# A change to a kernel

A Trainium2 kernel in raw Bass. Each change is traced through the code before it is run; then its result is given, and at the end why.

## The inputs

From the reference program:

~~~python
kernel_name = 'mk_decoder_preln_d4_seqx_r4_610c40'
~~~

The reference program's inputs, by name, type and shape:

~~~text
x: float32 [8, 256, 256]
ctx_1024: float32 [8, 256, 256]
mask_Bx1xSxS2_ik0: int32 [8, 1, 256, 256]
mask_Bx1xS2_ik0: int32 [8, 1, 256]
mask_BxS2_bk1: bool [8, 256]
L0_attn_in_proj_w: float32 [4864, 256]
L0_attn_in_proj_b: float32 [4864]
L0_attn_conv_w: float32 [2304, 4]
L0_attn_dt_bias: float32 [32]
L0_attn_A_log: float32 [32]
L0_attn_L: float32 [32, 15]
L0_attn_D: float32 [32]
L0_attn_norm_w: float32 [2048]
L0_attn_out_proj_w: float32 [256, 2048]
L0_attn_out_proj_b: float32 [256]
L0_xattn_Wq: float32 [256, 256]
L0_xattn_bq: float32 [256]
L0_xattn_Wk: float32 [256, 256]
L0_xattn_bk: float32 [256]
L0_xattn_Wv: float32 [256, 256]
L0_xattn_bv: float32 [256]
L0_xattn_Wo: float32 [256, 256]
L0_xattn_bo: float32 [256]
L0_ffn_gate_w: float32 [8, 256]
L0_ffn_gate_b: float32 [8]
L0_ffn_w1: float32 [8, 256, 256]
L0_ffn_b1: float32 [8, 256]
L0_ffn_w3: float32 [8, 256, 256]
L0_ffn_b3: float32 [8, 256]
L0_ffn_w2: float32 [8, 256, 256]
L0_ffn_b2: float32 [8, 256]
L0_ffn_ws1: float32 [512, 256]
L0_ffn_bs1: float32 [512]
L0_ffn_ws3: float32 [512, 256]
L0_ffn_bs3: float32 [512]
L0_ffn_ws2: float32 [256, 512]
L0_ffn_bs2: float32 [256]
L1_attn_Wq: float32 [256, 256]
L1_attn_Wk: float32 [256, 256]
L1_attn_Wv: float32 [256, 256]
L1_attn_Wo: float32 [256, 256]
L1_attn_bo: float32 [256]
L1_attn_w: float32 [16]
L1_attn_v: float32 [16]
L1_xattn_Wv: float32 [256, 256]
L1_xattn_Wk: float32 [256, 256]
L1_xattn_Wq: float32 [256, 256]
L1_xattn_Wo: float32 [256, 256]
L1_xattn_bo: float32 [256]
L1_ffn_w_gate: float32 [768, 256]
L1_ffn_w_up: float32 [768, 256]
L1_ffn_w_down: float32 [256, 768]
L2_attn_A: float32 [64]
L2_attn_B: float32 [64, 256]
L2_attn_C: float32 [256, 64]
L2_attn_D: float32 [256]
L2_attn_log_dt: float32 [256]
L2_ffn_switch_w: float32 [256, 8]
L2_ffn_switch_b: float32 [8]
L2_ffn_w1: float32 [8, 256, 1024]
L2_ffn_b1: float32 [8, 1024]
L2_ffn_w2: float32 [8, 1024, 256]
L2_ffn_b2: float32 [8, 256]
L3_attn_Wq: float32 [256, 256]
L3_attn_bq: float32 [256]
L3_attn_Wk: float32 [256, 256]
L3_attn_bk: float32 [256]
L3_attn_Wv: float32 [256, 256]
L3_attn_bv: float32 [256]
L3_attn_gamma: float32 [256]
L3_attn_beta: float32 [256]
L3_xattn_Wq: float32 [256, 512]
L3_xattn_Wkv: float32 [256, 1024]
L3_xattn_Wo: float32 [512, 256]
L3_xattn_ln_x_g: float32 [256]
L3_xattn_ln_x_b: float32 [256]
L3_xattn_ln_l_g: float32 [256]
L3_xattn_ln_l_b: float32 [256]
L3_xattn_ln_o_g: float32 [256]
L3_xattn_ln_o_b: float32 [256]
L3_ffn_gate_w: float32 [8, 256]
L3_ffn_we_gate: float32 [8, 256, 256]
L3_ffn_we_up: float32 [8, 256, 256]
L3_ffn_we_down: float32 [8, 256, 256]
L3_ffn_ws_gate: float32 [512, 256]
L3_ffn_ws_up: float32 [512, 256]
L3_ffn_ws_down: float32 [256, 512]
~~~

## The kernel

This version passes the check below. Parts that the changes do not touch are left out, as marked.

~~~python
from contextlib import ExitStack
import math
import numpy as np
import concourse.bass as bass
from concourse import mybir
P = 128
B, T, D = 8, 256, 256
N = B * T
NT = N // P
KD = D // P
TB = T // P
BLK = 512
NBLK = N // BLK
# ... lines 14 to 19 left out
ALU = mybir.AluOpType
AX = mybir.AxisListType
# ... lines 22 to 27 stand in the diff
    def __call__(self, name):
        if name not in self.by_name:
            self.by_name[name] = self.ctx.enter_context(self.nc.semaphore(f"{self.tag}_{name}"))
        return self.by_name[name]
    def clear(self):
        for s in self.by_name.values():
            self.nc.sync.sem_clear(s)
        self.nc.all_engine_barrier()
    def close(self):
        self.ctx.close()
class Ring:
    def __init__(self, sig, name, bufs):
        self.filled, self.emptied, self.bufs = sig(name + "_filled"), sig(name + "_emptied"), bufs
        self.n_in = self.n_out = 0
    def claim(self, eng):
        if self.n_in >= len(self.bufs):
            eng.wait_ge(self.emptied, self.n_in - len(self.bufs) + 1)
        self.n_in += 1
        return self.bufs[(self.n_in - 1) % len(self.bufs)]
    def fill(self, ins):
        ins.then_inc(self.filled, 1)
    def take(self, eng):
        self.n_out += 1
        eng.wait_ge(self.filled, self.n_out)
        return self.bufs[(self.n_out - 1) % len(self.bufs)]
    def empty(self, ins):
        ins.then_inc(self.emptied, 1)
class Chain:
    def __init__(self, eng, sem):
        self.eng, self.sem, self.n = eng, sem, 0
    def link(self, ins):
        self.n += 1
        ins.then_inc(self.sem, 1)
        self.eng.wait_ge(self.sem, self.n)
class Core:
    def __init__(self, nc, ctx, dram):
        self.nc, self.dram = nc, dram
        sb = lambda name, shape, dt=F32: ctx.enter_context(nc.sbuf_tensor(name, shape, dt))
# ... lines 66 to 68 left out
        self.xT = sb("x_feat", [P, KD, N])
        self.ident = sb("ident", [P, P])
        self.scattered = ctx.enter_context(nc.semaphore("rows_scattered"))
        self.returned = [ctx.enter_context(nc.semaphore(f"rows_returned{i}")) for i in range(4)]
        self.n_scattered, self.n_returned = 0, [0] * 4
        self.context_to_turn = False
# ... lines 75 to 80 stand in the diff
    def load(self, tag, pairs):
        nc, sig = self.nc, Signals(self.nc, tag)
        with nc.Block() as block:
            @block.sync
            def _(sp):
                for dst, src in pairs[0::2]:
                    sp.dma_start(dst, src).then_inc(sig("loaded_sp"), 16)
                sp.wait_ge(sig("loaded_sp"), 16 * len(pairs[0::2]))
            @block.scalar
            def _(act):
                for dst, src in pairs[1::2]:
                    act.dma_start(dst, src).then_inc(sig("loaded_act"), 16)
                if len(pairs) > 1:
                    act.wait_ge(sig("loaded_act"), 16 * len(pairs[1::2]))
# ... lines 95 to 98 left out
    sig = Signals(nc, tag)
# ... lines 100 to 102 left out
        def _(pe):
            for n in range(NBLK):
                for k in range(KD):
                    bank = ring.claim(pe)
                    for j in range(4):
                        last = nc.tensor.transpose(bank[:, j * P:(j + 1) * P], src[:, 4 * n + j, k * P:(k + 1) * P], c.ident[:])
                    ring.fill(last)
        @block.scalar
        def _(act):
            for n in range(NBLK):
                for k in range(KD):
                    bank = ring.take(act)
                    ring.empty(nc.scalar.activation(dstT[:, k, n * BLK:(n + 1) * BLK], bank[:], ACT.Copy))
    sig.clear()
    sig.close()
def normalise(c, tag, src, dst=None, dstT=None, gain=None, shift=None, eps=1e-5, loads=(), also=None, twice=False, gain_load=None):
    nc = c.nc
    sig = Signals(nc, tag)
    with ExitStack() as stack:
        sb = c.tiles(stack, tag)
        stats = sb("stats", [P, NT, 6])
        mv = sb("mv", [P, NT, 2])
        rstd = sb("rstd", [P, NT, 3])
        floor = sb("floor", [P, 1])
        var_scale, var_floor = (1.0 + eps, eps * eps) if twice else (1.0, eps)
        xs = None if dst is not None else [sb(f"xs{i}", [P, 4, D]) for i in range(2)]
# ... lines 129 to 131 left out
            def _(sp):
                if gain is not None:
                    sp.dma_start(*gain_load).then_inc(sig("gain"), 16)
                for to, come_from in loads:
                    sp.dma_start(to, come_from).then_inc(sig("loaded"), 16)
                if loads:
                    sp.wait_ge(sig("loaded"), 16 * len(loads))
# ... lines 139 to 180 left out
                def root(n):
                    ts = slice(4 * n, 4 * n + 4)
                    act.wait_ge(sig("mean_var"), n + 1)
                    nc.scalar.activation(rstd[:, ts, 1], mv[:, ts, 1], ACT.Ln, bias=floor[:, 0:1], scale=var_scale).then_inc(sig("log_var"), 1)
                    act.wait_ge(sig("log_var"), n + 1)
                    nc.scalar.activation(rstd[:, ts, 2], rstd[:, ts, 1], ACT.Exp, scale=-0.5).then_inc(sig("rstd"), 1)
# ... lines 187 to 215 left out
def routed(c, tag, top, F, gated, biases, renorm=False, capacity=None, shared=0, context=None):
    nc, w = c.nc, c.dram
    R, M, KINDS, SM = 8, F // P, 1 + gated, shared // P
    S = top * NT + R - 1
# ... lines 220 to 223 left out
    with ExitStack() as stack:
        sb = c.tiles(stack, tag)
        xn = sb("xn", [P, top, NT, W1])
        row_ids, spare_ids = sb("row_ids", [P, top, NT]), sb("spare_ids", [P, S])
        stats, mv, rstd = sb("stats", [P, NT, 6]), sb("mv", [P, NT, 2]), sb("rstd", [P, NT, 3])
# ... lines 229 to 231 left out
        ones = sb("ones", [P, R])
# ... lines 233 to 236 left out
        n_tiles, upto, before = sb("n_tiles", [P, R]), sb("upto", [P, R]), sb("before", [P, R])
# ... lines 238 to 244 left out
        xs = [sb(f"xs{i}", [P, W1]) for i in range(NX)]
# ... lines 246 to 269 left out
        sig = Signals(nc, tag)
# ... lines 271 to 283 left out
        with nc.Block() as block:
# ... lines 285 to 354 left out
                def turn(s):
                    pe.wait_ge(sig(f"xs{s % NX}"), 16 * (s // NX + 1))
                    bank = t_ring.claim(pe)
                    for k in range(KD):
                        last = nc.tensor.transpose(bank[:, k * P:(k + 1) * P], xs[s % NX][:, k * P:(k + 1) * P], c.ident[:])
                    t_ring.fill(last)
# ... lines 361 to 472 left out
                def root(n):
                    act.wait_ge(sig("var_eps"), n + 1)
                    a(rstd[:, 4 * n:4 * n + 4, 1], rstd[:, 4 * n:4 * n + 4, 0], ACT.Sqrt).then_inc(sig("std"), 1)
# ... lines 476 to 607 left out
            def _(dve):
# ... lines 609 to 728 left out
                for s in range(S + 1):
# ... lines 730 to 746 left out
                    if s:
# ... lines 748 to 753 left out
                        if biases:
                            ins = v.tensor_tensor(ys[j % 4][:], bank, down_b(j % NW), ALU.add)
# ... lines 756 to 793 left out
        sb = c.tiles(stack, tag + "_n")
        stats, mv, rstd, floor = sb("stats", [P, NT, 6]), sb("mv", [P, NT, 2]), sb("rstd", [P, NT, 2]), sb("floor", [P, 1])
        xs = [sb(f"xs{i}", [P, 4, D]) for i in range(2)]
        sig = Signals(nc, tag + "_n")
# ... lines 798 to 802 left out
            def _(sp):
                for to, come_from in first:
                    sp.dma_start(to, come_from).then_inc(sig("decay_consts"), 16)
                for to, come_from in pairs:
                    sp.dma_start(to, come_from).then_inc(sig("loaded"), 16)
                sp.wait_ge(sig("loaded"), 16 * len(pairs))
# ... lines 809 to 863 left out
            def _(pe):
                for n in range(NBLK):
                    pe.wait_ge(sig("normed"), n + 1)
                    for k in range(KD):
                        for j in range(4):
                            last = nc.tensor.transpose(c.banks[2 * n + k][:, j * P:(j + 1) * P], xs[n % 2][:, j, k * P:(k + 1) * P], c.ident[:])
                        last.then_inc(sig("transposed"), 1)
# ... lines 871 to 873 left out
                def root(n):
                    ts = slice(4 * n, 4 * n + 4)
                    act.wait_ge(sig("mean_var"), n + 1)
                    a(rstd[:, ts, 0], mv[:, ts, 1], ACT.Ln, bias=floor[:, 0:1]).then_inc(sig("log_var"), 1)
                    act.wait_ge(sig("log_var"), n + 1)
                    a(rstd[:, ts, 1], rstd[:, ts, 0], ACT.Exp, scale=-0.5).then_inc(sig("rstd"), 1)
# ... lines 880 to 914 left out
def softmax_attention(c, tag, H, rows, MQ, KT, DV, kind, scale, norm=None):
# ... lines 916 to 920 left out
    HT = P // DS
# ... lines 922 to 928 left out
    n, S = len(items), len(items[0][1])
    W = sum(nk for _, _, nk in items[0][1])
    PER_ROW = n // G
    LA, NP, NPT, NSB, RLAG = (2, 12, 8, 8, 4) if twins == 2 else (2, 6, 4, 4, 3)
    total, steps = ROWS * n, ROWS * n // G
# ... lines 934 to 941 left out
    turned = [(kind_, 0, i) for kind_, i in in_order if kind_ != "k"]
# ... lines 943 to 947 left out
    with ExitStack() as stack:
        sb = c.tiles(stack, tag)
# ... lines 950 to 959 left out
        bias = [sb(f"bias{i}", [P, TB if kind == "pairs" else 1, NK]) for i in range(2)]
# ... lines 961 to 977 left out
            stats, mv, rstd = sb("stats", [P, TB, 6]), sb("mv", [P, TB, 2]), sb("rstd", [P, TB, 3])
# ... lines 979 to 993 left out
                def _(pool):
                    for v_ in v:
                        nc.gpsimd.memset(v_[:], 0.0)
                    for e in range(twins):
                        for other in range(twins):
                            nc.gpsimd.memset(summing[:, e, other * DV:(other + 1) * DV], 1.0 if other == e else 0.0)
            sig.clear()
            sig.close()
        sig = Signals(nc, tag)
        with nc.Block() as block:
# ... lines 1004 to 1036 left out
                def claim(key):
                    i = turn_index[key]
                    if i >= 2:
                        pe.wait_ge(t_emptied(turned[i - 2]), n_emptied[turned[i - 2]])
                    return t_bank(key)
# ... lines 1042 to 1158 left out
                def take(key):
                    act.wait_ge(t_filled, turn_index[key] + 1)
                    return t_bank(key)
# ... lines 1162 to 1182 left out
                def root(r):
                    if kind == "latent":
                        act.wait_ge(sig("var_eps"), r + 1)
                        nc.scalar.activation(rstd[:, :, 1], rstd[:, :, 0], ACT.Ln).then_inc(sig("log_var"), 1)
                        act.wait_ge(sig("log_var"), r + 1)
                        nc.scalar.activation(rstd[:, :, 2], rstd[:, :, 1], ACT.Exp, scale=-0.5).then_inc(sig("std"), 1)
# ... lines 1189 to 1243 left out
            def _(dve):
# ... lines 1245 to 1252 left out
                        vec.tensor_scalar(b_[:], m_[:], 0.0, -1e20, ALU.is_equal, ALU.mult).then_inc(sig("bias"), 1)
# ... lines 1254 to 1257 left out
                        vec.tensor_scalar(b_[:, :, 0:T], b_[:, :, 0:T], 3e38, None, ALU.mult).then_inc(sig("bias"), 1)
# ... lines 1259 to 1275 left out
                def scale_mask(g):
# ... lines 1277 to 1281 left out
                    if causal:
                        ins = vec.scalar_tensor_tensor(out=s[:], in0=bank[:, 0:W], scalar=1e-18, in1=rhat[:, items[i][0], :],
# ... lines 1284 to 1335 left out
                    vec.tensor_tensor(xr, xr, y[:], ALU.add).then_inc(sig("added"), 1)
# ... lines 1337 to 1389 left out
        sb = c.tiles(stack, "L2x")
        xb, cb, v = ([sb(f"{n}{i}", [P, TB, D]) for i in range(k)] for n, k in (("xb", 3), ("cb", 2), ("v", 3)))
        mask = [sb(f"mask{i}", [P, T], I32) for i in range(2)]
        bias = [sb(f"bias{i}", [P, T]) for i in range(2)]
# ... lines 1394 to 1396 left out
        sig = Signals(nc, "L2x")
# ... lines 1398 to 1406 left out
                def _(sp):
                    for r in range(ROWS):
                        if r >= 2:
                            sp.wait_ge(sig("bias"), r - 1)
                        sp.dma_start(mask[r % 2][:], w["mask_keys"][row_of(r)].to_broadcast([P, T])).then_inc(sig(f"mask{r % 2}"), 16)
# ... lines 1412 to 1471 left out
                        vec.tensor_tensor(xr, xr, y[i % 2][:], ALU.add).then_inc(sig("added"), 1)
# ... lines 1473 to 1478 left out
                            vec.tensor_scalar(bias[r % 2][:], mask[r % 2][:], -16e9, None, ALU.mult).then_inc(sig("bias"), 1)
# ... lines 1480 to 1496 left out
        sb = c.tiles(stack, "L3xn")
# ... lines 1498 to 1501 left out
def layer1_ffn(c):
    nc, w = c.nc, c.dram
    I = 768
    MI = I // P
# ... lines 1506 to 1510 left out
    with ExitStack() as stack:
        sb = c.tiles(stack, "L1f")
# ... lines 1513 to 1524 left out
        def scale_of(ch, vec, t, factor=None):
# ... lines 1526 to 1537 left out
        def clip(ch, vec, a, low=True):
# ... lines 1539 to 1541 left out
        sig = Signals(nc, "L1f")
        with nc.Block() as block:
# ... lines 1544 to 1551 left out
                def turn(n):
                    pe.wait_ge(sig("dequantised"), ORDER.index(n) + 1)
                    for i, o0, o1 in pieces(n):
                        bank = turned.claim(pe)
                        for o in range(o0, o1):
                            last = nc.tensor.transpose(bank[:, (o - o0) * P:(o - o0 + 1) * P], nat[n][:, o, i * P:(i + 1) * P], c.ident[:])
                        turned.fill(last)
# ... lines 1559 to 1635 left out
            def _(pool):
                for i, n in enumerate(("x", "gate", "up", "mix", "out")):
                    pool.wait_ge(sig("maxima"), i + 1)
                    nc.gpsimd.partition_all_reduce(s[n][:, 0:1], s[n][:, 0:1], P, bass.bass_isa.ReduceOp.max).then_inc(sig("reduced"), 1)
            @block.vector
            def _(dve):
# ... lines 1642 to 1701 left out
                vec.tensor_reduce(s["mix"][:, 0:1], mx[:, 0, :], AX.X, ALU.max).then_inc(sig("maxima"), 1)
                dve.wait_ge(sig("reduced"), 3)
                scale_of(ch, vec, s["up"])
                vec.sem_inc(sig("scale_up"), 1)
# ... lines 1706 to 1709 left out
                vec.sem_inc(sig("scale_mix"), 1)
# ... lines 1711 to 1720 left out
                vec.tensor_reduce(s["out"][:, 0:1], mx[:, 1, :], AX.X, ALU.max).then_inc(sig("maxima"), 1)
                dve.wait_ge(sig("reduced"), 5)
                scale_of(ch, vec, s["out"], factor=s["up"][:, 0:1])
                vec.sem_inc(sig("scale_out"), 1)
                def add(q):
                    dve.wait_ge(sig("y"), q + 1)
                    xs = c.x[:, 2 * q:2 * q + 2, :].rearrange("p t d -> p (t d)")
                    vec.scalar_tensor_tensor(out=xs, in0=c.banks[q % 6][:], scalar=s["out"][:, 1:2], in1=xs,
                                             op0=ALU.mult, op1=ALU.add).then_inc(sig("y_added"), 1)
                for q in range(N // OUT):
                    dve.wait_ge(sig("out_rounded"), q + 1)
                    clip(ch, vec, gate[:, :, q * OUT:(q + 1) * OUT])
                    vec.sem_inc(sig("out_q"), 1)
# ... lines 1734 to 1736 left out
                    add(q)
# ... lines 1738 to 1879 stand in the diff
    nc, w = c.nc, c.dram
    H, DH = 16, 16
    SHIFT = 0.21
    with ExitStack() as stack:
        sb = c.tiles(stack, "L3a")
        xn = sb("xn", [P, NT, D])
# ... lines 1886 to 1888 left out
        ones, diag = sb("ones", [P, P]), sb("blockdiag", [P, P])
# ... lines 1890 to 1894 left out
        row = lambda n: w[n].rearrange("(a n) -> a n", a=1)
# ... lines 1896 to 1899 left out
        sig = Signals(nc, "L3a")
        with nc.Block() as block:
            qk_banks, v_bank, sum_bank, turned_bank, kv_bank, out_bank = c.banks[0:2], c.banks[2], c.banks[3], c.banks[4], c.banks[5], c.banks[6]
            @block.tensor
            def _(pe):
                mm = nc.tensor.matmul
                def project(r):
                    x = lambda k, t: c.xT[:, k, r * T + t * P:r * T + (t + 1) * P]
                    for t in range(TB):
# ... lines 1909 to 1912 left out
                        mm(qk_banks[t][:], ones[0:1, :], bqk[0:1, :], start=False, stop=True).then_inc(sig("qk"), 1)
# ... lines 1914 to 1986 left out
            def _(dve):
# ... lines 1988 to 2016 left out
                def residual(r):
                    res, z, stats, mv, rstd = res_r[r % 2], z_r[r % 2], stats_r[r % 2], mv_r[r % 2], rstd_r[r % 2]
# ... lines 2019 to 2031 left out
                def finish(r):
                    res, mv, rstd = res_r[r % 2], mv_r[r % 2], rstd_r[r % 2]
# ... lines 2034 to 2055 left out
def layer0_xattn(c):
    nc, w = c.nc, c.dram
    H, DH, G = 16, 16, 4
    STEPS = H // G
    with ExitStack() as stack:
        sb = c.tiles(stack, "L0x")
# ... lines 2062 to 2065 left out
        ones, twin = sb("ones", [P, P]), sb("twin", [P, 2])
# ... lines 2067 to 2071 left out
        eq, rq, ek, rk = sb("eq", [P, KD, T]), sb("rq", [P, KD, T]), sb("ek", [P, TB, D]), sb("rk", [P, TB, D])
        den = [sb(f"den{i}", [P, KD, T]) for i in range(2)]
# ... lines 2074 to 2085 stand in the diff
                    nc.gpsimd.memset(k2_[:], 0.0)
            @block.vector
            def _(dve):
# ... lines 2089 to 2094 stand in the diff
            with nc.Block() as block:
                s_ring = Ring(sig, "s", c.banks[0:G])
                acc = c.banks[4:6]
                a_ring, d_ring = Ring(sig, "a", [c.banks[6]]), Ring(sig, "d", [c.banks[7]])
# ... lines 2099 to 2107 stand in the diff
                            for kd in range(KD):
                                last = mm(bank[:, m * T:(m + 1) * T], weights[:, kd, m * P:(m + 1) * P], src[r % 2][:, kd, :],
                                          start=(kd == 0), stop=(kd == KD - 1))
                        ring.fill(last)
# ... lines 2112 to 2128 left out
                    def scores(u):
                        r, gi = divmod(u, STEPS)
# ... lines 2131 to 2140 left out
                    def weigh(u):
                        r, gi = divmod(u, STEPS)
# ... lines 2143 to 2146 left out
                        pe.wait_ge(s_ring.emptied, (u + 1) * G)
# ... lines 2148 to 2159 left out
                    for u in range(total + 1):
                        r, gi = divmod(u, STEPS)
# ... lines 2162 to 2173 left out
                        if gi == 2 and r + 1 < ROWS:
                            pe.wait_ge(sig("sliced"), 2 * (r + 2))
                            features(r + 1, a_ring, wq, xb)
# ... lines 2177 to 2182 stand in the diff
                def _(act):
                    a = nc.scalar.activation
                    def cut(r):
                        a(xb[r % 2][:], c.xT[:, :, bass.ts(row_of(r), T)], ACT.Copy).then_inc(sig("sliced"), 1)
                        a(cb[r % 2][:], c.ctxT[:, :, bass.ts(row_of(r), T)], ACT.Copy).then_inc(sig("sliced"), 1)
                    cut(0)
                    cut(1)
                    for r in range(ROWS):
# ... lines 2191 to 2193 left out
                        for m in range(KD):
                            part = bank[:, m * T:(m + 1) * T]
# ... lines 2196 to 2198 left out
                        act.wait_ge(a_ring.emptied, a_ring.n_out)
                        a(eq[:], eq[:], ACT.Exp, scale=-1.0).then_inc(sig("exp_q"), 1)
# ... lines 2201 to 2203 left out
                        for m in range(KD):
                            for e in range(2):
                                last = a(v[r % 2][:, e, m, :], bank[:, m * T:(m + 1) * T], ACT.Identity, bias=bvt[:, e, m:m + 1], scale=twin[:, e:e + 1])
                        a_ring.empty(last)
                        act.wait_ge(a_ring.emptied, a_ring.n_out)
                        act.sem_inc(sig("v"), 1)
                        act.wait_ge(sig("k_min"), r + 1)
# ... lines 2211 to 2216 stand in the diff
                    def keys(r):
                        pool.wait_ge(sig("exp_q"), r + 1)
                        tt(q[r % 2][:], rq[:], eq[:], ALU.add).then_inc(sig("q"), 1)
                        pool.wait_ge(sig("k"), r + 1)
                        for e in range(2):
# ... lines 2222 to 2229 stand in the diff
                    wide = lambda a: a[:].unsqueeze(1).to_broadcast([P, TB, D])
                    by_token = lambda bank: bank[:].rearrange("p (t d) -> p t d", t=TB)
                    flat = lambda a: a[:].rearrange("p t d -> p (t d)")
                    def raw_keys(r):
                        bank = d_ring.take(dve)
                        d_ring.empty(vec.tensor_tensor(rk[:], by_token(bank), wide(bk), ALU.add))
                        dve.wait_ge(d_ring.emptied, d_ring.n_out)
# ... lines 2237 to 2241 left out
                    def divide(r):
                        dve.wait_ge(sig("inverse"), KD * (r + 1))
                        dve.wait_ge(sig("weighted"), STEPS * (r + 1))
                        for t in range(TB):
                            ts = slice(t * P, (t + 1) * P)
                            vec.tensor_tensor(cT[:, :, ts], acc[t][:, 0:D].rearrange("p (m t) -> p m t", m=KD), den[r % 2][:, :, ts],
                                              ALU.mult).then_inc(sig("cT"), 1)
                    def denominators(r):
                        bank, d = d_ring.take(dve), den[r % 2]
                        d_ring.empty(vec.tensor_tensor(d[:], q[r % 2][:], bank[:].rearrange("p (m t) -> p m t", m=KD), ALU.mult))
                        dve.wait_ge(d_ring.emptied, d_ring.n_out)
# ... lines 2253 to 2257 left out
                    def add(r):
                        bank = d_ring.take(dve)
                        if r:
                            dve.wait_ge(sig("added"), r)
                        d_ring.empty(vec.tensor_tensor(y[:], by_token(bank), wide(bo), ALU.add))
                        dve.wait_ge(d_ring.emptied, d_ring.n_out)
                        xr = c.x[:, bass.ts(row_of(r), TB), :]
                        vec.tensor_tensor(xr, xr, y[:], ALU.add).then_inc(sig("added"), 1)
                    def masks(u):
                        if u >= 2:
                            dve.wait_ge(sig("weighted"), u - 1)
# ... lines 2269 to 2274 stand in the diff
                        r, gi = divmod(u, STEPS)
                        if gi == 3 and r + 1 < ROWS:
                            raw_keys(r + 1)
                        masks(u)
                        if gi == 0:
                            if r:
                                divide(r - 1)
# ... lines 2282 to 2287 stand in the diff
                            keys(r + 1)
                    divide(ROWS - 1)
                    add(ROWS - 1)
            sig.clear()
        sig.close()
def layer0_attn(c):
# ... lines 2294 to 2297 left out
    NPX, NPH = MX // 2, H // 2
# ... lines 2299 to 2326 left out
    order = [key for s in steps for key in items_at(s)]
# ... lines 2328 to 2331 left out
    with ExitStack() as stack:
        sb = c.tiles(stack, "L0a")
# ... lines 2334 to 2342 left out
        ones, tiny = near[:, 1, :], sb("tiny", [P, 1])
        row = lambda n: w[n].rearrange("(a n) -> a n", a=1)
# ... lines 2345 to 2355 left out
        pre, sp = sb("pre", [P, 2, MH, T]), sb("sp", [P, 2, MH, T])
# ... lines 2357 to 2364 left out
        ex = [sb(f"ex{i}", [P, 2, T]) for i in range(3)]
        xs = [sb(f"xs{i}", [P, TB, T]) for i in range(2)]
# ... lines 2367 to 2371 left out
        stats, mv, rstd = sb("stats", [P, NT, 6]), sb("mv", [P, NT, 2]), sb("rstd", [P, NT, 3])
        normed = lambda n, j: xs[j // 2][:, j % 2, :] if n == 3 else (yzT if n == 1 else zT)[:, j, :]
        sig = Signals(nc, "L0a")
# ... lines 2375 to 2418 left out
                def claim(key):
                    i = index[key]
                    if i >= 3:
                        taken(pe, order[i - 3])
                    return bank_of(key)
# ... lines 2424 to 2451 left out
                def turn(rho, p):
                    bank = claim(("XT", rho, p))
                    pe.wait_ge(sig("silu"), chunk(rho, p) + 1)
                    for t in range(TB):
                        for j in range(2):
                            last = tp(bank[:, t * T + j * P:t * T + (j + 1) * P], xf[chunk(rho, p) % 4][:, j, t * P:(t + 1) * P], c.ident[:])
                    last.then_inc(sig("misc"), 1)
# ... lines 2459 to 2562 left out
                def empty(ins, key):
                    ins.then_inc(emptied_by(key), 1)
# ... lines 2565 to 2759 left out
                def empty(ins, key):
                    ins.then_inc(emptied_by(key), 1)
# ... lines 2762 to 2963 left out
def pack(inputs):
# ... lines 2965 to 2979 left out
    spread = lambda v: np.broadcast_to(v[:, None, :], (v.shape[0], P, v.shape[1]))
# ... lines 2981 to 2999 left out
def pack_attention(i, a, rows, cols, tr):
# ... lines 3001 to 3017 left out
    a["L3x_ln"] = np.stack([cols(i[f"L3_xattn_ln_{n}"]) for n in ("l_g", "l_b", "x_g", "x_b")], 1)
# ... lines 3019 to 3021 left out
        a[f"L1f_{n}"] = i[f"L1_ffn_w_{n}"].reshape(o // P, P, k).transpose(1, 0, 2)
    a["L2a_c"] = i["L2_attn_C"].reshape(KD, P, 64).transpose(1, 0, 2)
    a["L2a_b"] = i["L2_attn_B"].T.reshape(KD, P, 64).transpose(1, 0, 2)
    a["L2a_a"], a["L2a_d"], a["L2a_ldt"] = i["L2_attn_A"], cols(i["L2_attn_D"]), cols(i["L2_attn_log_dt"])
    a["iota64"] = np.broadcast_to(np.arange(64, dtype=np.float32), (P, 64))
    a["L3a_wqk"] = rows(np.concatenate([i["L3_attn_Wq"].T, i["L3_attn_Wk"].T], 1))
    a["L3a_wv"], a["L3a_bv"] = rows(i["L3_attn_Wv"].T), i["L3_attn_bv"]
    a["L3a_bqk"] = np.concatenate([i["L3_attn_bq"], i["L3_attn_bk"]])
    a["L3a_gamma"], a["L3a_beta"] = i["L3_attn_gamma"], i["L3_attn_beta"]
    freq = (1.0 / 10000.0 ** (np.arange(0, D, 2, dtype=np.float32) / D)).astype(np.float32)
    ang = np.arange(T, dtype=np.float32)[:, None] * freq
    paired = lambda e, o: np.stack([e, o], -1).reshape(TB, P, D).transpose(1, 0, 2).astype(np.float32)
# ... lines 3034 to 3042 left out
    order = np.concatenate([np.arange(4096, 4352), np.arange(2048, 4096)])
# ... lines 3044 to 3056 left out
    for k in range(7):
        for j in range(P >> (k + 1)):
            start, half = j << (k + 1), 1 << k
# ... lines 3060 to 3082 left out
        sig = Signals(nc, "last")
        with nc.Block() as block:
            @block.sync
            def _(sp):
                sp.dma_start(out, c.x[:]).then_inc(sig("stored"), 16)
                sp.wait_ge(sig("stored"), 16)
# ... lines 3089 to 3094 left out
    dram = {k: nc.dram_tensor(f"in_{k}", v.shape, mybir.dt.from_np(v.dtype), kind="ExternalInput").ap()
            for k, v in arrays.items()}
# ... lines 3097 to 3101 left out
~~~

## The check

Each version is built for the chip and then run in the instruction-level simulator with its race detector on. The run must end, and the outputs must be finite and agree with the reference within bounds. A version can fail by a data race, a semaphore race, a deadlock, NaN or inf, wrong values, a read of memory that it has not written, or a refusal by the build. The simulator fills memory that was never written with NaN and refuses most reads of bytes that still belong to an earlier tile.

## Change 1, to the kernel above

~~~diff
--- before.py
+++ after.py
@@ -22,6 +22,7 @@
 ROWS = 8
 SPARE = (2 * NT + 7) * P
 ROUND = 12582912.0
+TAPS, TAP_GROUPS = 64, 4
 class Signals:
     def __init__(self, nc, tag):
         self.nc, self.tag, self.ctx, self.by_name = nc, tag, ExitStack(), {}
@@ -75,6 +76,7 @@
         self.kv_rows = nc.dram_tensor("context_keys_values", [B, P, 2 * KD * BLK], F32).ap()
         self.xs_rows = nc.dram_tensor("rows_by_expert", [(2 * NT + 7) * P, D + 1], F32).ap()
         self.ys_rows = nc.dram_tensor("rows_by_token", [SPARE + 2 * N, D], F32).ap()
+        self.tap_rows = nc.dram_tensor("conv_taps", [TAP_GROUPS, 3 * TAPS, D // TAP_GROUPS], F32).ap()
         self.banks = [ctx.enter_context(nc.psum_tensor(f"bank{i}", [P, BLK], F32)) for i in range(8)]
     def tiles(self, stack, tag):
         return lambda name, shape, dt=F32: stack.enter_context(self.nc.sbuf_tensor(f"{tag}_{name}", shape, dt))
@@ -1738,142 +1740,96 @@
         sig.clear()
         sig.close()
 def layer2_attn(c):
-    nc, w = c.nc, c.dram
-    L, S = 64, 64
-    HL, HT = L // 2, T // 2
-    START = (L - 1) // 2
-    EDGE = HL // 2
-    C_PE = 9
+    nc = c.nc
+    L, W = TAPS, D // TAP_GROUPS
+    PER_BANK = BLK // NT
+    xn = c.xT[:].rearrange("p k n -> p (k n)").rearrange("p (t d) -> p t d", d=D)
     with ExitStack() as stack:
         sb = c.tiles(stack, "L2a")
-        taps, hs = sb("taps", [P, KD, L]), sb("hs", [P, KD, HL])
-        half = [sb(f"half{i}", [P, KD, B, HT + 2 * EDGE]) for i in range(3)]
-        h_of = lambda i, k, j: taps[:, k, 2 * j + i:2 * j + i + 1] if i < 2 else hs[:, k, j:j + 1]
-        with ExitStack() as inner:
-            sw = c.tiles(inner, "L2a")
-            cm, bm = sw("cm", [P, KD, S]), sw("bm", [P, KD, S])
-            am, dvec, ldt = sw("am", [P, S]), sw("dvec", [P, KD]), sw("ldt", [P, KD])
-            power, ones = sw("power", [P, L]), sw("ones", [P, P])
-            la = sw("la", [P, L, S])
-            ex = [sw(f"ex{k}", [P, L, S]) for k in range(KD)]
-            normalise(c, "n2a", c.x, dstT=c.xT, loads=[(cm[:], w["L2a_c"]), (bm[:], w["L2a_b"]), (dvec[:], w["L2a_d"]), (ldt[:], w["L2a_ldt"]),
-                              (power[:], w["iota64"]), (ones[:], w["tri_strict_ones"][:, 1, :]), (am[:], w["L2a_a"].rearrange("(a n) -> a n", a=1).to_broadcast([P, S]))])
-            sig = Signals(nc, "L2a_k")
-            with nc.Block() as block:
-                @block.gpsimd
-                def _(pool):
-                    for h in half:
-                        nc.gpsimd.memset(h[:, :, :, 0:EDGE], 0.0)
-                        nc.gpsimd.memset(h[:, :, :, EDGE + HT:], 0.0)
-                @block.tensor
-                def _(pe):
-                    for k in range(KD):
-                        last = nc.tensor.matmul(c.banks[0][:, 0:S], ones[:], cm[:, k, :], start=(k == 0), stop=(k == KD - 1))
-                    last.then_inc(sig("c_sum"), 1)
-                @block.vector
-                def _(dve):
-                    ch = Chain(dve, sig("dve_chain"))
-                    vec = nc.vector
-                    vec.tensor_tensor(la[:], power[:].unsqueeze(2).to_broadcast([P, L, S]),
-                                      am[:].unsqueeze(1).to_broadcast([P, L, S]), ALU.mult).then_inc(sig("exponents"), 1)
-                    dve.wait_ge(sig("c_sum"), 1)
-                    ch.link(vec.tensor_tensor(cm[:], c.banks[0][:, 0:S].unsqueeze(1).to_broadcast([P, KD, S]), bm[:], ALU.mult))
-                    dve.wait_ge(sig("parted"), 2)
-                    vec.tensor_tensor(half[2][:, :, :, EDGE:EDGE + HT], half[0][:, :, :, EDGE:EDGE + HT], half[1][:, :, :, EDGE:EDGE + HT], ALU.add)
-                    for k in range(KD):
-                        dve.wait_ge(sig("powers"), k + 1)
-                        ch.link(vec.tensor_tensor(ex[k][:], ex[k][:], cm[:, k, :].unsqueeze(1).to_broadcast([P, L, S]), ALU.mult))
-                        ch.link(vec.tensor_reduce(taps[:, k, :], ex[k][:], AX.X, ALU.add))
-                    ch.link(vec.tensor_tensor(taps[:, :, START], taps[:, :, START], dvec[:], ALU.add))
-                    by_phase = taps[:].rearrange("p k (j i) -> p k j i", i=2)
-                    vec.tensor_tensor(hs[:], by_phase[:, :, :, 0], by_phase[:, :, :, 1], ALU.add)
-                @block.scalar
-                def _(act):
-                    for i in range(2):
-                        for k in range(KD):
-                            last = nc.scalar.activation(half[i][:, k, :, EDGE:EDGE + HT],
-                                                        c.xT[:, k, :].rearrange("p (b t i) -> p b t i", b=B, i=2)[:, :, :, i], ACT.Copy)
-                        last.then_inc(sig("parted"), 1)
-                    nc.scalar.activation(ldt[:], ldt[:], ACT.Exp).then_inc(sig("dt"), 1)
-                    act.wait_ge(sig("dt"), 1)
-                    act.wait_ge(sig("exponents"), 1)
-                    for k in range(KD):
-                        nc.scalar.activation(ex[k][:], la[:], ACT.Exp, scale=ldt[:, k:k + 1]).then_inc(sig("powers"), 1)
-            sig.clear()
-            sig.close()
-        even = [sb(f"even{k}", [P, B, HT + 1]) for k in range(KD)]
-        both = [sb(f"both{k}", [P, B, HT]) for k in range(KD)]
-        y = [sb(f"y{k}", [P, B, T]) for k in range(KD)]
-        diag = sb("diag", [P, KD, HL + C_PE, P])
-        ON_PE = [(1, j) for j in range(HL)] + [(2, j) for j in range(C_PE)]
+        band = [sb(f"band{g}", [P, L, W]) for g in range(TAP_GROUPS)]
+        moved = sb("moved", [P, B, TB + 1, D])
+        stats, mv, rstd, floor = sb("stats", [P, NT, 6]), sb("mv", [P, NT, 2]), sb("rstd", [P, NT, 2]), sb("floor", [P, 1])
+        low, high = slice(0, P // 2), slice(P // 2, P)
         sig = Signals(nc, "L2a")
         with nc.Block() as block:
-            moved = lambda i, k, j: half[i][:, k, :, HL - 1 - j:HL - 1 - j + HT + (i == 0)]
-            odd_banks = lambda k: c.banks[4 * k:4 * k + 2]
-            both_banks = lambda k: c.banks[4 * k + 2:4 * k + 4]
+            @block.sync
+            def _(sp):
+                rows = c.tap_rows.tensor
+                for g in range(TAP_GROUPS):
+                    sp.dma_start(band[g][:].rearrange("p t d -> p (t d)"),
+                                 bass.AP(rows, (g * 3 * L + P - 1) * W, [[-W, P], [1, L * W]])).then_inc(sig(f"band{g}"), 16)
+                for g in range(TAP_GROUPS):
+                    sp.wait_ge(sig(f"band{g}"), 16)
+            @block.gpsimd
+            def _(pool):
+                nc.gpsimd.memset(moved[low, :, 0, :], 0.0).then_inc(sig("edges"), 1)
+                nc.gpsimd.memset(moved[high, :, TB, :], 0.0).then_inc(sig("edges"), 1)
+            @block.vector
+            def _(dve):
+                vec = nc.vector
+                ch = Chain(dve, sig("dve_chain"))
+                vec.memset(floor[:], 1e-5).then_inc(sig("floor"), 1)
+                for n in range(NBLK + 1):
+                    if n < NBLK:
+                        for t in range(4 * n, 4 * n + 4):
+                            last = vec.bn_stats(stats[:, t, :], c.x[:, t, :])
+                        ch.link(last)
+                        for t in range(4 * n, 4 * n + 4):
+                            last = vec.bn_aggr(mv[:, t, :], stats[:, t, :])
+                        last.then_inc(sig("mean_var"), 1)
+                    if n:
+                        dve.wait_ge(sig("rstd"), n)
+                        for t in range(4 * n - 4, 4 * n):
+                            last = vec.tensor_scalar(xn[:, t, :], c.x[:, t, :], mv[:, t, 0:1], rstd[:, t, 1:2], ALU.subtract, ALU.mult)
+                        last.then_inc(sig("normed"), 1)
+                dve.wait_ge(sig("normed"), NBLK)
+                for q in range(8):
+                    dve.wait_ge(sig("convolved"), q + 1)
+                    xs = c.x[:, :, q * PER_BANK:(q + 1) * PER_BANK]
+                    vec.tensor_tensor(xs, xs, c.banks[q][:].rearrange("p (d t) -> p t d", t=NT), ALU.add)
             @block.scalar
             def _(act):
-                for k in range(KD):
-                    for n, (i, j) in enumerate(ON_PE):
-                        nc.scalar.activation(diag[:, k, n, :], c.ident[:], ACT.Copy, scale=h_of(i, k, j)).then_inc(sig("diagonal"), 1)
+                a = nc.scalar.activation
+                def root(n):
+                    ts = slice(4 * n, 4 * n + 4)
+                    act.wait_ge(sig("mean_var"), n + 1)
+                    a(rstd[:, ts, 0], mv[:, ts, 1], ACT.Ln, bias=floor[:, 0:1]).then_inc(sig("log_var"), 1)
+                    act.wait_ge(sig("log_var"), n + 1)
+                    a(rstd[:, ts, 1], rstd[:, ts, 0], ACT.Exp, scale=-0.5).then_inc(sig("rstd"), 1)
+                def move(n):
+                    act.wait_ge(sig("normed"), n + 1)
+                    rows = slice(4 * n // TB, (4 * n + 4) // TB)
+                    by_row = xn[:, 4 * n:4 * n + 4, :].rearrange("p (b t) d -> p b t d", t=TB)
+                    a(moved[high, rows, 0:TB, :], by_row[low], ACT.Copy).then_inc(sig("moved"), 1)
+                    a(moved[low, rows, 1:TB + 1, :], by_row[high], ACT.Copy).then_inc(sig("moved"), 1)
+                nc.scalar.preload_act_table_set("natural_log_exp_and_others")
+                act.wait_ge(sig("floor"), 1)
+                root(0)
+                root(1)
+                for n in range(NBLK):
+                    if 2 <= n + 1 < NBLK:
+                        root(n + 1)
+                    move(n)
             @block.tensor
             def _(pe):
-                def turn(k):
-                    pe.wait_ge(sig("joined"), k + 1)
-                    for q in range(4):
-                        for a in range(4):
-                            t = 4 * q + a
-                            last = nc.tensor.transpose(c.banks[q][:, a * P:(a + 1) * P], y[k][:, t // TB, t % TB * P:(t % TB + 1) * P], c.ident[:])
-                        last.then_inc(sig("turned"), 1)
-                for k in range(KD):
-                    for n, (i, j) in enumerate(ON_PE):
-                        pe.wait_ge(sig("diagonal"), k * len(ON_PE) + n + 1)
-                        for q in range(2):
-                            last = nc.tensor.matmul((odd_banks(k) if i == 1 else both_banks(k))[q][:], diag[:, k, n, :],
-                                                    moved(i, k, j)[:, q * 4:(q + 1) * 4, :],
-                                                    start=(j == 0), stop=(j == (HL if i == 1 else C_PE) - 1))
-                        if j == (HL if i == 1 else C_PE) - 1:
-                            last.then_inc(sig("on_pe"), 1)
-                        if k == 1 and i == 1 and j == HL // 2:
-                            turn(0)
-                pe.wait_ge(sig("added"), 4)
-                turn(1)
-            @block.vector
-            def _(dve):
-                ch = Chain(dve, sig("dve_chain"))
-                vec = nc.vector
-                def taps_of(k, acc, i, js, less=None):
-                    for n, j in enumerate(js):
-                        if n == 0 and less is None:
-                            ch.link(vec.tensor_scalar(acc, moved(i, k, j), h_of(i, k, j), None, ALU.mult))
-                        else:
-                            ch.link(vec.scalar_tensor_tensor(out=acc, in0=moved(i, k, j), scalar=h_of(i, k, j), in1=less if n == 0 else acc,
-                                                             op0=ALU.mult, op1=ALU.subtract if n == 0 else ALU.add))
-                def join(k):
-                    by_phase = y[k][:].rearrange("p b (t i) -> p b t i", i=2)
-                    flat = lambda bank: bank[:].rearrange("p (b t) -> p b t", b=4)
-                    dve.wait_ge(sig("on_pe"), 2 * k + 2)
-                    for q in range(2):
-                        rows = slice(4 * q, 4 * q + 4)
-                        vec.tensor_tensor(by_phase[:, rows, :, 1], even[k][:, rows, 1:HT + 1], flat(odd_banks(k)[q]), ALU.add)
-                        last = vec.tensor_tensor(both[k][:, rows, :], both[k][:, rows, :], flat(both_banks(k)[q]), ALU.add)
-                    ch.link(last)
-                    for q in range(2):
-                        rows = slice(4 * q, 4 * q + 4)
-                        last = vec.tensor_tensor(by_phase[:, rows, :, 0], both[k][:, rows, :], flat(odd_banks(k)[q]), ALU.subtract)
-                    last.then_inc(sig("joined"), 1)
-                def add(k):
-                    for q in range(4):
-                        dve.wait_ge(sig("turned"), 4 * k + q + 1)
-                        xs = c.x[:, 4 * q:4 * q + 4, k * P:(k + 1) * P]
-                        vec.tensor_tensor(xs, xs, c.banks[q][:].rearrange("p (a d) -> p a d", a=4), ALU.add).then_inc(sig("added"), 1)
-                for k in range(KD):
-                    taps_of(k, even[k][:], 0, range(HL))
-                    taps_of(k, both[k][:], 2, range(C_PE, HL), less=even[k][:, :, 0:HT])
-                    if k == 1:
-                        add(0)
-                    join(k)
-                add(1)
+                as_it_lies = lambda d: xn[:, :, d]
+                before = lambda d: moved[:, :, 0:TB, d]
+                behind = lambda d: moved[:, :, 1:TB + 1, d]
+                quarters = [(before, 1), (as_it_lies, 0), (as_it_lies, 1), (behind, 0)]
+                pe.wait_ge(sig("normed"), NBLK)
+                pe.wait_ge(sig("moved"), 2 * NBLK)
+                pe.wait_ge(sig("edges"), 2)
+                for d in range(D):
+                    g, j = divmod(d, W)
+                    if j == 0:
+                        pe.wait_ge(sig(f"band{g}"), 16)
+                    at = d % PER_BANK * NT
+                    for q, (window, half) in enumerate(quarters):
+                        taps = band[g][:, half * L // 2:(half + 1) * L // 2, j]
+                        last = nc.tensor.matmul(c.banks[d // PER_BANK][q * L // 2:(q + 1) * L // 2, at:at + NT], taps, window(d),
+                                                start=True, stop=True)
+                    if d % PER_BANK == PER_BANK - 1:
+                        last.then_inc(sig("convolved"), 1)
         sig.clear()
         sig.close()
 def layer3_attn(c):
@@ -2074,12 +2030,28 @@
         att = [sb(f"att{i}", [P, 3 * P]) for i in range(2 * G)]
         cT, y = sb("cT", [P, KD, T]), sb("y", [P, TB, D])
         row = lambda n: w[n].rearrange("(a n) -> a n", a=1)
+        L, START, CHUNKS, SPAN = TAPS, (TAPS - 1) // 2, 4, TAPS // 4
+        t_cm, t_bm, t_am, t_power = sb("t_cm", [P, KD, L]), sb("t_bm", [P, KD, L]), sb("t_am", [P, L]), sb("t_power", [P, L])
+        t_dvec, t_ldt = sb("t_dvec", [P, KD]), sb("t_ldt", [P, KD])
+        t_la = [sb(f"t_la{i}", [P, SPAN, L]) for i in range(CHUNKS)]
+        t_ex = [sb(f"t_ex{i}", [P, SPAN, L]) for i in range(CHUNKS * KD)]
+        taps, t_rows, t_zeros = sb("taps", [P, KD, L]), sb("t_rows", [L, D]), sb("t_zeros", [L, D])
+        tap_loads = [(t_cm[:], w["L2a_c"]), (t_bm[:], w["L2a_b"]), (t_dvec[:], w["L2a_d"]), (t_ldt[:], w["L2a_ldt"]),
+                     (t_power[:], w["iota64"]), (t_am[:], row("L2a_a").to_broadcast([P, L]))]
         normalise(c, "n0x", c.x, dstT=c.xT, also=(c.ctx, c.ctxT) if c.context_to_turn else None, loads=[(wq[:], w["L0x_wq"]), (wv[:], w["L0x_wv"]), (wk[:], w["L0x_wk"]), (wo[:], w["L0x_wo"]),
                           (bq[:], w["L0x_bq"]), (bv[:], w["L0x_bv"]), (bk[:], row("L0x_bk").to_broadcast([P, D])),
                           (bo[:], row("L0x_bo").to_broadcast([P, D])), (causal[:], w["causal"]), (twin[:], w["twin"]),
-                          (ones[:], w["tri_strict_ones"][:, 1, :])])
+                          (ones[:], w["tri_strict_ones"][:, 1, :])] + tap_loads)
         sig = Signals(nc, "L0x_z")
         with nc.Block() as block:
+            @block.tensor
+            def _(pe):
+                for kd in range(KD):
+                    last = nc.tensor.matmul(c.banks[0][:, 0:L], ones[:], t_cm[:, kd, :], start=(kd == 0), stop=(kd == KD - 1))
+                last.then_inc(sig("c_sum"), 1)
+            @block.scalar
+            def _(act):
+                nc.scalar.activation(t_ldt[:], t_ldt[:], ACT.Exp)
             @block.gpsimd
             def _(pool):
                 for k2_ in k2:
@@ -2089,6 +2061,9 @@
                 nc.vector.tensor_scalar(nbq[:], bq[:], -1.0, None, ALU.mult)
                 for e in range(2):
                     nc.vector.tensor_scalar(bvt[:, e, :], bv[:], twin[:, e:e + 1], None, ALU.mult)
+                dve.wait_ge(sig("c_sum"), 1)
+                nc.vector.tensor_tensor(t_cm[:], c.banks[0][:, 0:L].unsqueeze(1).to_broadcast([P, KD, L]), t_bm[:], ALU.mult)
+        sig.clear()
         sig.close()
         sig = Signals(nc, "L0x")
         with nc.Fori(0, B // ROWS) as turn:
@@ -2099,9 +2074,25 @@
                 row_of = lambda r: turn * ROWS + r
                 total = ROWS * STEPS
                 heads = lambda gi: [8 * (gi // 2) + 2 * d + gi % 2 for d in range(G)]
+                @block.sync
+                def _(sp):
+                    sp.wait_ge(sig("tap_zeros"), 1)
+                    rows = c.tap_rows.rearrange("g k d -> k g d")
+                    spread = lambda a: a.rearrange("k (g d) -> k g d", g=TAP_GROUPS)
+                    sp.dma_start(rows[0:L], spread(t_zeros[:])).then_inc(sig("tap_rows"), 16)
+                    sp.dma_start(rows[2 * L:3 * L], spread(t_zeros[:])).then_inc(sig("tap_rows"), 16)
+                    sp.wait_ge(sig("tap_turned"), 1)
+                    sp.dma_start(rows[L:2 * L], spread(t_rows[:])).then_inc(sig("tap_rows"), 16)
+                    sp.wait_ge(sig("tap_rows"), 48)
                 @block.tensor
                 def _(pe):
                     mm = nc.tensor.matmul
+                    def turn_taps():
+                        pe.wait_ge(sig("taps"), 1)
+                        bank = a_ring.claim(pe)
+                        for kd in range(KD):
+                            last = nc.tensor.transpose(bank[0:L, kd * P:(kd + 1) * P], taps[:, kd, :], c.ident[:])
+                        a_ring.fill(last)
                     def features(r, ring, weights, src):
                         bank = ring.claim(pe)
                         for m in range(KD):
@@ -2177,6 +2168,8 @@
                             tokens(d_ring, wk, cb[(r + 1) % 2])
                         if gi == 3 and r + 1 < ROWS:
                             features(r + 1, a_ring, wv, cb)
+                        if u == total - 3:
+                            turn_taps()
                     pe.wait_ge(sig("cT"), TB * ROWS)
                     tokens(d_ring, wo, cT)
                 @block.scalar
@@ -2211,6 +2204,14 @@
                         a(ek[:], ek[:], ACT.Exp).then_inc(sig("exp_k"), 1)
                         if r + 2 < ROWS:
                             cut(r + 2)
+                        if r < CHUNKS:
+                            act.wait_ge(sig("tap_exponents"), r + 1)
+                            for kd in range(KD):
+                                a(t_ex[KD * r + kd][:], t_la[r][:], ACT.Exp, scale=t_ldt[:, kd:kd + 1]).then_inc(sig("tap_powers"), 1)
+                    bank = a_ring.take(act)
+                    a_ring.empty(a(t_rows[:], bank[0:L, 0:D], ACT.Copy))
+                    act.wait_ge(a_ring.emptied, a_ring.n_out)
+                    act.sem_inc(sig("tap_turned"), 1)
                 @block.gpsimd
                 def _(pool):
                     tt = nc.gpsimd.tensor_tensor
@@ -2222,8 +2223,23 @@
                             own = lambda a: a.rearrange("p t (u e d) -> p t u e d", e=2, d=DH)[:, :, :, e, :]
                             last = nc.gpsimd.tensor_copy(own(k2[r % 2][:, :, e, :]), own(k[r % 2][:]))
                         last.then_inc(sig("k2"), 1)
+                    def tap_exponents(i):
+                        part = t_power[:, i * SPAN:(i + 1) * SPAN]
+                        tt(t_la[i][:], part.unsqueeze(2).to_broadcast([P, SPAN, L]), t_am[:].unsqueeze(1).to_broadcast([P, SPAN, L]),
+                           ALU.mult).then_inc(sig("tap_exponents"), 1)
+                    def tap_products(i):
+                        for kd in range(KD):
+                            n = KD * i + kd
+                            pool.wait_ge(sig("tap_powers"), n + 1)
+                            tt(t_ex[n][:], t_ex[n][:], t_cm[:, kd, :].unsqueeze(1).to_broadcast([P, SPAN, L]),
+                               ALU.mult).then_inc(sig("tap_products"), 1)
+                    nc.gpsimd.memset(t_zeros[:], 0.0).then_inc(sig("tap_zeros"), 1)
                     for r in range(ROWS):
                         keys(r)
+                        if r < CHUNKS:
+                            tap_exponents(r)
+                        if 1 <= r <= CHUNKS:
+                            tap_products(r - 1)
                 @block.vector
                 def _(dve):
                     vec = nc.vector
@@ -2269,6 +2285,14 @@
                         for d in range(G):
                             bank = s_ring.take(dve)
                             s_ring.empty(vec.tensor_tensor(att[(u % 2) * G + d][:], bank[:, 0:3 * P], causal[:], ALU.mult))
+                    def sum_taps(i):
+                        for kd in range(KD):
+                            n = KD * i + kd
+                            dve.wait_ge(sig("tap_products"), n + 1)
+                            vec.tensor_reduce(taps[:, kd, i * SPAN:(i + 1) * SPAN], t_ex[n][:], AX.X, ALU.add).then_inc(sig("tap_sums"), 1)
+                    def add_skip():
+                        dve.wait_ge(sig("tap_sums"), CHUNKS * KD)
+                        vec.tensor_tensor(taps[:, :, START], taps[:, :, START], t_dvec[:], ALU.add).then_inc(sig("taps"), 1)
                     raw_keys(0)
                     keys(0)
                     for u in range(total):
@@ -2282,6 +2306,10 @@
                             denominators(r)
                         if gi in (1, 2):
                             invert(r, gi - 1)
+                        if gi == 1 and 2 <= r <= CHUNKS + 1:
+                            sum_taps(r - 2)
+                        if gi == 1 and r == CHUNKS + 2:
+                            add_skip()
                         if gi == 2 and r:
                             add(r - 1)
                         if gi == 3 and r + 1 < ROWS:
~~~

### Trace

1. Hunks in order.
 - Constants `TAPS, TAP_GROUPS = 64, 4`.
 - New DRAM tensor `tap_rows` [4, 192, 64].
 - `layer2_attn` rewritten: `band` 4×[128,64,64], `moved` [128,8,3,256], xn viewed in `c.xT`, all eight banks, semaphores band0-3, edges, floor, mean_var, log_var, rstd, normed, moved, convolved.
 - `layer0_xattn`: tap tiles, six more loads in `normalise`, PE and DVE work in block "L0x_z" on bank 0 with c_sum, an ACT Exp of `t_ldt` there, and an added `sig.clear()`.
 - Its main block: an SP program storing `tap_rows`, `turn_taps` on bank 6 through `a_ring`, exponentials on ACT, products on Pool, sums on DVE.

2. Is the band read inside the tensor and fully written? The source offset is `(g * 3 * L + P - 1) * W` with steps `[[-W, P], [1, L * W]]`. So band[g][p,t,j] is row 127-p+t of group g. For p=127, t=0 it is row 0; for p=0, t=63 it is row 190. All lie in 0..191. The stores cover rows 0..63 and 128..191 (zeros) and 64..127 (`t_rows`), each as [64,4,64] on both sides. The element (k,g,d) comes from t_rows[k, 64g+d], which is what `divmod(d, W)` expects. The SP program waits `tap_rows` 48, the total of the three DMAs, so all have landed before that block ends; the later loads are issued afterwards. The negative DRAM step is addressing only; the Trainium skill does not say that a DMA refuses it. A small doubt remains there.

3. Does the convolution agree with the removed one? Removed: phase 1 output 2t+1 takes taps[2j] with even sample index t+1+15-j, position 2t+32-2j. Hence y[o] = sum of taps[l]·x[o+31-l]. New: lhsT[p,m] = tap 63-p+32·half+m for output o = 32q+m. The needed sample is 32q-32-32·half+p.
 - q=0, half=1: p-64. `before` has moved[high, t] = same tile low, moved[low, t] = tile t-1 high. It agrees.
 - q=1, half=0: p. `as_it_lies`. Agrees.
 - q=2, half=1: p. Agrees.
 - q=3, half=0: p+64. `behind` reads moved[low, t+1] = tile t high and moved[high, t+1] = tile t+1 low. Agrees.
 Edges: moved[low,:,0] and moved[high,:,2] are zeroed by Pool; ACT writes high 0:2 and low 1:3. Every byte that is read is written, with no overlap.

4. PSUM in layer 2. Does `start=True` on each matmul destroy anything? `PER_BANK` = 512/16 = 32; d=0 goes to bank 0 columns 0..15, d=31 to columns 496..511, d=255 to bank 7. Each matmul is a whole group, K=128, M=32, N=16, at partitions 32q. The PSUM page says that a first matmul clears bits and not data over its bank and quadrants, so neighbouring columns keep their values. The output start selects the column tile at 0/32/64/96 by the TensorE page. The moving [128,8,2] operand against a [32,16] output has the same form as the removed `moved(...)[:, q*4:(q+1)*4, :]` against a flat bank. `convolved` rises on the last matmul of a bank; matmuls complete in program order. DVE reads bank q only after q+1, while PE writes a later bank. No collision is left.

5. Layer 2 ordering. DVE: statistics 0 (mean_var 1), statistics 1 (2), wait rstd 1, normalise 0, and so on to n=4. ACT: root0, root1, move0, root2, move1, root3, move2, move3. root2 needs mean_var 3, issued by DVE at n=2 after rstd 1, which root0 gave. move3 needs normed 4, which follows rstd 4 from root3. No cycle. mv is read by `tensor_scalar` after rstd n, which follows mean_var n. PE waits normed 4, moved 8 (two per move) and edges 2. The residual adds touch c.x after `dve.wait_ge(sig("normed"), NBLK)`. The bank view "p (d t) -> p t d" matches `at = d % PER_BANK * NT`. xn is 16×256 = 4096 elements, the size of xT.

6. Block "L0x_z". `ones` and `t_cm` are loaded by `normalise`, whose SP waits for all 17 loads. PE sums into bank 0; DVE waits c_sum and overwrites `t_cm` after PE has read it. ACT squashes `t_ldt` through Exp with no increment; its reader is in the next block, behind the block end and the barrier in the new `sig.clear()`. Closed.

7. Main block, first trip. Pool: t_zeros, keys(0), tap_exponents(0). ACT r=0 issues exp_k before `act.wait_ge(sig("tap_exponents"), r + 1)`. Could this ring close? Pool's keys(r) needs exp_q r+1 and k r+1; DVE's keys(r) needs the exp_k that ACT has already issued. DVE reaches keys(r) at u=4r-1 using PE work of row r-1. ACT's `cut(r + 2)` also comes before the wait. Nothing returns to the blocked ACT instruction.

8. Middle trip. Pool iteration r runs tap_products(r-1), waiting tap_powers 2(r-1)+kd+1 from ACT iteration r-1, already released. DVE sum_taps(i) at r=i+2, gi=1 (u=9 for i=0, u=21 for i=3) waits products up to 2i+2, made in Pool iteration i+1, whose keys were supplied at u=4i+3. tap_sums reaches 8; add_skip at u=25 waits 8 on its own engine before touching column 31. Each t_la tile is written once and then read, and each t_ex tile is written by ACT and then multiplied in place by Pool, under a semaphore.

9. Last trip. `total` = 32, so turn_taps runs at u=29, after the last a_ring feature at u=27. Its claim is the 17th on one bank and waits emptied 16, given by ACT's v copy of r=7. `taps` arrives from DVE u=25, which needs no PE work from u=29 on. ACT takes 17 after its loop, copies bank[0:64, 0:256], waits, then raises tap_turned. The order of fills and takes agrees. Loop count: B // ROWS = 1, so no second turn reuses tiles.

10. Space. Layer 0 grows by 16 KiB (t_la), 32 KiB (t_ex) and about 4 KiB. The full total cannot be formed since tile lines are left out; the visible shapes put it near 195 to 200 of about 208 KiB. In layer 2, band takes 64 KiB and moved 24 KiB, against the removed diag, half, y and powers. No visible overflow.

11. Operand legality. ACT copies from partitions 0..63 to 64..127 and back start on quadrants. Pool touches only SBUF. `preload_act_table_set` has no other visible call, so its spelling rests on unseen lines.

12. Weighing. No fault was found. The riskiest new access is the reversed overlapping read of `tap_rows` into `band`; `sp.wait_ge(sig("tap_rows"), 48)` closes its order and row range 0..190 its bounds. Residual risk: build rules for the negative step and layer 0 space. The forecast is that the version will pass.

Verdict before the run: it passes the check (chance of passing: 82 in 100).

### Result

The version was refused by the build.

~~~text
ValueError: I-26283: neuron-cc cannot compile the DMA traced at kernel.py:1759. Its source access pattern on conv_taps is [[-64, 128], [1, 4096]] ([step, count] in elements, after Bass reshaped it to match the other side), starting at element 8128. Dim 0 has a step of -64, and only a later dim may step backwards through DRAM. Issue one DMA for each step of dim 0, or copy in forward order and reorder afterwards (a matmul with a flipped identity reverses the partitions of finite values).
  line 3127, in kernel: r = run_bass_kernel_spmd(nc, [{f"in_{k}": v for k, v in arrays.items()}], core_ids=[0])
~~~

## Trying a fix

The message concerns the `band` load in `layer2_attn`. Its source on conv_taps has dim 0 `[-W, P]` = [-64, 128], starting for g=0 at (P - 1) * W = 127 * 64 = 8128. Steps 2 and 12 of the trace named the negative step only as a doubt and left it open; the build allows a backward step in a later dim alone. The added line's row is 127-p+t, so the partition walks backwards. With the 192 rows stored in reverse, the row is 64+p-t: dim 0 steps forward and the tap dim backward. The middle 64 rows must then hold tap 63-k. A reversed store would put the backward step in its dim 0, so the exponents are reversed instead: `t_power` becomes 63 - l, and the skip column 31 becomes 32. The zero rows are symmetric.

~~~diff
--- before.py
+++ after.py
@@ -1757,6 +1757,6 @@
                 rows = c.tap_rows.tensor
                 for g in range(TAP_GROUPS):
-                    sp.dma_start(band[g][:].rearrange("p t d -> p (t d)"),
-                                 bass.AP(rows, (g * 3 * L + P - 1) * W, [[-W, P], [1, L * W]])).then_inc(sig(f"band{g}"), 16)
+                    sp.dma_start(band[g][:],
+                                 bass.AP(rows, (g * 3 * L + L) * W, [[W, P], [-W, L], [1, W]])).then_inc(sig(f"band{g}"), 16)
                 for g in range(TAP_GROUPS):
                     sp.wait_ge(sig(f"band{g}"), 16)
@@ -2031,5 +2031,5 @@
         cT, y = sb("cT", [P, KD, T]), sb("y", [P, TB, D])
         row = lambda n: w[n].rearrange("(a n) -> a n", a=1)
-        L, START, CHUNKS, SPAN = TAPS, (TAPS - 1) // 2, 4, TAPS // 4
+        L, START, CHUNKS, SPAN = TAPS, TAPS - 1 - (TAPS - 1) // 2, 4, TAPS // 4
         t_cm, t_bm, t_am, t_power = sb("t_cm", [P, KD, L]), sb("t_bm", [P, KD, L]), sb("t_am", [P, L]), sb("t_power", [P, L])
         t_dvec, t_ldt = sb("t_dvec", [P, KD]), sb("t_ldt", [P, KD])
@@ -2060,4 +2060,5 @@
             def _(dve):
                 nc.vector.tensor_scalar(nbq[:], bq[:], -1.0, None, ALU.mult)
+                nc.vector.tensor_scalar(t_power[:], t_power[:], -1.0, float(L - 1), ALU.mult, ALU.add)
                 for e in range(2):
                     nc.vector.tensor_scalar(bvt[:, e, :], bv[:], twin[:, e:e + 1], None, ALU.mult)
~~~

Dim 0 now steps +64 and only the tap dim steps -64, as the message permits. Rows 64+p-t span 1..191 and hold tap 63-p+t as before, with zeros outside. The reversal of 0..63 is exact, and the block end orders it before Pool reads it. Runs shrink to 64 elements: 8192 per load, about 512 per engine, far below the limit. No tile is added. Another build rule or a hidden fault in the unseen lines remains possible, but passing is likely. Chance of passing: 82 in 100.

The patched version passed the check.

The run confirms that the build accepts a forward dim 0 with a backward tap dim, and that the reversed taps give right values in the simulator; the patched version was not run on a chip. The patch cures the fault for the check and adds no order. It gives up the load's contiguous runs of 4096 elements for runs of 64. No other printed DMA needs mending, and no hunk was tested alone.

## Why change 1 failed

The rule that decides comes from the message: in a DMA, dim 0 of a DRAM access pattern may not step backwards. Bounds are not the complaint, since every element that the pattern names lies within the tensor. Before the change this fault could not arise, because the taps never left SBUF: `moved` sliced `half` in forward order and no DMA read a reversed window.

On a chip. The build refuses this version, so no program exists and nothing reaches a chip.

The trace in hindsight. Step 2 met the deciding pattern and let it through: "The negative DRAM step is addressing only". It took the lack of an objection for permission, with only "A small doubt remains there". Step 11, on operand legality, went over ACT, Pool and the table preload but not the DMA. Step 12 named the right access and listed "build rules for the negative step" as a residual risk. Its support was order and row range, and neither concerns whether the compiler takes a reversed dim 0.

The evidence was printed: `[[-W, P], ...` is a hand-built pattern whose partition dim runs backwards, and none of the printed DMAs of the passing kernel has that form. That called for a much lower chance than 82.

Steps 2 and 3 hold on which row was read and which tap each element of `band` must hold. The patched version reads row 64+p-t of each group instead of row 127-p+t, and keeps the same tap in each element of `band`. The space doubt in step 10 did not materialise: the patched version has the same tiles and passes.

To carry over. When a change adds a hand-built DRAM pattern to a DMA, check the sign of the step of dim 0 as a legality question of its own, after bounds and order: the compiler refuses a negative one there.
